# A change to a kernel

A Trainium2 kernel in raw Bass. Each change is traced through the code before it is run; then its result is given, and at the end why.

## The inputs

The reference program's inputs, by name, type and shape:

~~~text
L0_attn_x: float32 [8, 512, 128]
L0_attn_Wq: float32 [128, 128]
L0_attn_bq: float32 [128]
L0_attn_Wk: float32 [128, 128]
L0_attn_bk: float32 [128]
L0_attn_Wv: float32 [128, 128]
L0_attn_bv: float32 [128]
L0_attn_Wp: float32 [128, 128]
L0_attn_bp: float32 [128]
L0_attn_lambda_q1: float32 [8, 1, 8]
L0_attn_lambda_k1: float32 [8, 1, 8]
L0_attn_lambda_q2: float32 [8, 1, 8]
L0_attn_lambda_k2: float32 [8, 1, 8]
L0_ffn_router_weight: float32 [8, 128]
L0_ffn_ff_pre_act_weight: float32 [8, 512, 128]
L0_ffn_gate_weight: float32 [8, 512, 128]
L0_ffn_ff_post_act_weight: float32 [8, 128, 512]
L1_attn_W_K: float32 [16, 64, 128]
L1_attn_W_Q: float32 [16, 64, 128]
L1_attn_W_V: float32 [16, 64, 128]
L1_attn_W_O: float32 [128, 1024]
L1_ffn_router_w: float32 [128, 8]
L1_ffn_router_bias: float32 []
L1_ffn_gate_w: float32 [8, 128, 64]
L1_ffn_up_w: float32 [8, 128, 64]
L1_ffn_down_w: float32 [8, 64, 128]
L1_ffn_s_gate_w: float32 [128, 256]
L1_ffn_s_up_w: float32 [128, 256]
L1_ffn_s_down_w: float32 [256, 128]
~~~

## The kernel

This version passes the check below. Parts that the changes do not touch are left out, as marked.

~~~python
from collections import Counter
import numpy as np
import concourse.bass as bass
from concourse import mybir
from concourse.alu_op_type import AluOpType as ALU
F32 = mybir.dt.float32
F32R = mybir.dt.float32r
BF16 = mybir.dt.bfloat16
I32 = mybir.dt.int32
U32 = mybir.dt.uint32
ACT = mybir.ActivationFunctionType
AX = mybir.AxisListType
NB = 8
# ... lines 14 to 31 left out
UNITS = [(b, r, qb) for b in range(NB) for r in range(8) for qb in (3, 0, 2, 1)]
NU = len(UNITS)
# ... lines 34 to 76 left out
def schedule():
    units = []
    def add(kind, *key):
        units.append((kind, key))
    def quarter(Gr, kb):
        return [("scores", Gr, 4 * kb + c) for c in (1, 3, 0, 2)]
# ... lines 83 to 127 left out
    def behind(b, at):
# ... lines 129 to 164 left out
        if last:
            if at == 10:
                add("rows_at", p)
            elif at in (11, 12):
                for t in (0, 1):
                    add("scatter", p, 2 * at - 22 + t)
            elif at == 13:
                add("table", 0)
            elif at in (14, 15):
                add("weights", at - 14)
                add("rows", at - 14)
        if b > 1:
            if at == 0:
                add("rows_at", b - 2)
            if at in (4, 6, 8, 10):
                add("scatter", b - 2, at // 2 - 2)
    add("zero", 0)
    for unit in (("ln", "p", 0), ("ones_of_v",), ("apply", "p", 0), ("ln", "p", 1), ("turn", 0), ("apply", "p", 1),
                 ("q", 0), ("low", "q", 0), ("k", 0), ("low", "k", 0), ("turn", 1)):
        add(*unit)
    for m in range(8):
        add("stack", 0, m)
    add("v", 0)
    add("q", 1)
    for m in range(8, 16):
        add("stack", 0, m)
    add("low", "q", 1)
    add("consts")
    for n, more in enumerate(([("k", 1)], [("low", "k", 1)], [("v", 1), ("zero", 1)], [])):
        for unit in quarter(0, n) + more:
            add(*unit)
    add("parts", 0)
    add("shift", 0)
    add("land", 0)
    for b in range(2):
        add("bias_x", b)
    add("ones", 1)
    for n in range(4):
        for unit in quarter(1, n):
            add(*unit)
    add("lam")
    add("parts", 1)
    def order_of(Gr):
        return JS if Gr + 2 < NG else (0, 1, 2, 3)
    for Gr in range(NG):
        b, g = Gr // 4, Gr % 4
        for kb in range(4):
            before = (Gr, kb - 1) if kb else (Gr - 1, 3)
            four = quarter(Gr + 2, kb) if Gr + 2 < NG else []
            for n, j in enumerate(order_of(Gr)):
                if n == 3:
                    if before[0] >= 0:
                        for i in order_of(before[0]):
                            add("pv", *before, i)
                    if kb == 0 and Gr > 0:
                        add("take", Gr - 1)
                    for unit in beside(b, 4 * g + kb):
                        add(*unit)
                if n < 2:
                    add("exp", Gr, kb, j)
                for unit in four[n:n + 1]:
                    add(*unit)
                if n >= 2:
                    add("exp", Gr, kb, j)
            behind(b, 4 * g + kb)
            if Gr == 0 and kb == 1:
                add("late", 0)
            if Gr == 2 and kb == 1:
                add("late", 1)
    for j in order_of(NG - 1):
        add("pv", NG - 1, 3, j)
    add("take", NG - 1)
    half = [0]
    def last_batch():
        add("fin", NG - 1)
        yield
        yield from project(NB - 1)
    def qk_weights():
        for a in range(4):
            add("wqk", a)
            yield
    def capacity():
        add("weigh")
        yield
        while half[0] == 0:
            yield
# ... lines 251 to 256 stand in the diff
        add("over")
        yield
        add("spread", "more")
        yield
        add("more")
        yield
        add("tied")
        yield
        add("keep")
        yield
        for n in range(2):
            add("back", n)
            yield
        add("share")
        yield
    def returned(b):
        for t in range(4):
            for n in range(2):
                add("fetch", b, t, n)
                yield
        for t in range(4):
            add("combine", b, t)
            yield
    def prep1(b):
        add("ln", "c", b)
        yield
        add("apply", "c", b)
        yield
        add("turn1", b)
        yield
    def begin():
        yield from returned(0)
        yield from prep1(0)
        for a in range(2):
            add("heads", 0, 0, a)
            yield
    def chained(*parts):
        for p in parts:
            yield from p
    side = chained(last_batch(), route(NB - 1), table(1), qk_weights(), capacity())
    add("rows", 2)
    add("weights", 2)
    add("xturn", 0)
    for p in range(NP_):
        if p == NCH[0] + 2:
            for x in side:
                pass
            side = begin()
        add("hidden", p, 0)
        add("hidden", p, 1)
        half[0] = 0
        next(side, None)
        if p + 1 < NP_:
            add("xturn", p + 1)
        add("hidden", p, 2)
        add("hidden", p, 3)
        half[0] = 1
        if not NCH[0] + 2 <= p < NCH[0] + 9:
            next(side, None)
        if p:
            add("outward", p - 1)
        if p + 3 < NP_:
            add("rows", p + 3)
            add("weights", p + 3)
    add("outward", NP_ - 1)
    for x in side:
# ... lines 323 to 335 stand in the diff
            add("v1", b + 1, n // 2, n % 2)
    def after_round(k, b):
        if k == 2 and b + 1 < NB:
            add("ln", "c", b + 1)
        if k == 3 and b + 1 < NB:
            add("apply", "c", b + 1)
        if b > 0:
            if k == 5:
                add("ln", "d", b - 1)
            elif k == 6:
                add("apply", "d", b - 1)
            elif k == 11:
                add("likely", "d", b - 1)
                add("bias", b - 1)
# ... lines 350 to 358 stand in the diff
        yield
        add("apply", "d", NB - 1)
        yield
        add("rturn1", NB - 1)
        yield
        add("logits", "d", NB - 1)
        yield
        add("likely", "d", NB - 1)
        add("bias", NB - 1)
        add("top", "d", NB - 1)
        yield
        add("chosen", "d", NB - 1)
# ... lines 371 to 377 stand in the diff
        u, p, z = 2 * x, 2 * x - 2, (x - 3) // 2
        now, old = x < NU // 2, 0 <= p < NU
        if now:
            if k == 8 and b + 2 < NB:
                back = returned(b + 2)
            add("scores1", u)
            add("scores1", u + 1)
            add("soft", u)
            add("exp1", u, 0)
            r = 8 * b + k // 2 + 1
            if r < 8 * NB:
                add("heads", r // 8, r % 8, k % 2)
        if old:
            add("turnp", p, 0)
            add("turnp", p, 1)
        if now:
            add("exp1", u, 1)
            add("soft", u + 1)
            add("exp1", u + 1, 0)
# ... lines 397 to 405 stand in the diff
                add("v1", 0, t, 1)
        if now:
            beside_round(k, b)
        if old:
            add("turnp", p + 1, 0)
            add("turnp", p + 1, 1)
        if now:
            for _ in range(4 if x < 16 else 2):
                next(back, None)
            after_round(k, b)
    proj = last_route()
    for t in range(NT + 2):
        if t < NT:
            add("gate", t)
        if 0 <= t - 2 < NT:
            add("down", t - 2)
        if t < NT:
            add("gate2", t)
        next(proj, None)
        if 0 <= t - 1 < NT:
            add("turn4", t - 1)
        if t == 26:
            for x in proj:
                pass
    return units
def program(nc, T, out):
    order = schedule()
    def of(*kinds):
        if len(kinds) == 1:
            return [key for kind, key in order if kind == kinds[0]]
        return [(kind, *key) for kind, key in order if kind in kinds]
    PE, DVE, ACTE, POOL, SP = (Engine(e) for e in (nc.tensor, nc.vector, nc.scalar, nc.gpsimd, nc.sync))
    V, S, G, M, Q = nc.vector, nc.scalar, nc.gpsimd, nc.tensor, nc.sync
    def sb(name, shape, dt=F32):
        return nc.alloc_sbuf_tensor(name, shape, dt)
    def dram(name, shape, dt=F32):
        return nc.dram_tensor(name, shape, dt, kind="Internal").ap()
    def whole(t):
        return t[tuple(slice(None) for _ in t.shape)]
    ar1 = sb("ar1", [128, 16384])
    ar1r = nc.alloc_sbuf_tensor_at("ar1r", [128, 16384], F32R, offset=AR1_AT)
    x = sb("x", [128, NT, 128])
    identf = sb("identf", [128, 128])
    onesf = sb("onesf", [128, 128])
    ustrict = sb("ustrict", [128, 128])
    maskf = sb("maskf", [128, 512])
    mhalf = sb("mhalf", [128, 32])
    w0 = sb("w0", [128, 4, 128])
    bqk = sb("bqk", [128, 2])
    bvp = sb("bvp", [128, 2, 128])
    lam = sb("lam", [8, 4, 8])
    lamw = sb("lamw", [8, 32])
    nlv = sb("nlv", [128, 1])
    warm = sb("warm", [128, 4])
    ar2 = sb("ar2", [128, 8192])
    xn = sb("xn", [128, 4, 128])
    xnT = [sb(f"xnT{i}", [128, 512]) for i in range(2)]
    ln_sets = [[sb(f"ln_{n}{i}", [128, *d]) for n, d in (("st", (4, 6)), ("mv", (4, 2)), ("ve", (4,)), ("rs", (4,)))]
               for i in range(2)]
    bank = [nc.alloc_psum_tensor(f"bank{i}", [128, 512], F32) for i in range(4)]
    pS = [nc.alloc_psum_tensor(f"pS{i}", [128, 1024], F32) for i in range(2)]
    misc = bank[3]
    rt0 = sb("rt0", [128, E])
    cst = sb("cst", [128, 193])
    c_pass, c_row, c_p, c_seg8 = cst[:, 0:35], cst[:, 35:105], cst[:, 105:106], cst[:, 106:138]
    c_steps, c_list = (cst[:, 138:154], cst[:, 154:170]), (cst[:, 170:178], cst[:, 178:186])
    rr = sb("rr", [128, 11, NT, E])
    rd, rp, rsrt, rg, rq, rpx, rsel, rw, rpos, rf0, rf1 = (rr[:, n] for n in range(11))
    re_ = sb("re", [128, 5, E, NT])
    ewm, eg, eq, epos, etmp = (re_[:, n] for n in range(5))
    rsum = sb("rsum", [128, NT + 2, E])
    escan_ = sb("escan", [128, 256])
    escan = escan_[:, :]
    rs8 = sb("rs8", [128, 96])
    tab = sb("tab", [128, 4, NCH[0]])
    r32 = [sb(f"r32_{n}", [128, NT]) for n in range(4)]
    kw_ = [sb(f"kw{n}", [128, NT]) for n in range(2)]
    sidx = [sb(f"sidx{n}", [128, NT], U32) for n in range(2)]
    idx = [sb(f"idx{n}", [128, NT], U32) for n in range(2)]
    widx = [sb(f"widx{h}", [128, NCH[h]], U32) for h in range(2)]
# ... lines 486 to 557 left out
    for kind, key in order:
# ... lines 559 to 562 left out
        elif kind == "turn4":
            misc_uses.append(("turn4", *key))
        elif kind in BY_ACT or kind in BY_DVE:
# ... lines 566 to 632 left out
    s_v = Signal(nc, "values1", of("values"))
    s_z = Signal(nc, "z_taken", [k for k in of("values") if k[1] == 3])
    s_w1 = Signal(nc, "gates1", of("weigh1"))
# ... lines 636 to 676 left out
    def sync_program():
# ... lines 678 to 699 left out
        def qk_weights(a):
            if a == 0:
                SP.wait_ge(*low_done("k", NB - 1))
            elif a == 1:
# ... lines 704 to 757 left out
    def tensor_program():
# ... lines 759 to 806 left out
        def exp_(Gr, kb, j):
            b, i, a = Gr // 4, 2 * (Gr % 4) + j // 2, j % 2
            n, rows = s_st.no[Gr, kb, j], slice(64 * a, 64 * a + 64)
# ... lines 810 to 815 left out
            M.matmul(bST[n % 3], kst[b % 2][rows, i, 128 * kb:128 * kb + 128], qst[b % 2][rows, i, :], start=True,
                     stop=True).then_inc(*s_st.inc(Gr, kb, j))
        def pv(Gr, kb, j):
# ... lines 819 to 822 left out
            PE.wait_ge(*s_ex.at(Gr, kb, j))
            M.matmul(bO[32 * j:32 * j + 32, :], vst[b % 2][:, kb, 4 * g + j, :], pt[s_pv.no[Gr, kb, j] % NPT],
                     start=(kb == 0), stop=(kb == 3)).then_inc(*s_pv.inc(Gr, kb, j))
# ... lines 826 to 969 left out
        def values(pair, kb):
# ... lines 971 to 978 left out
            if kb == 0 and pair:
                PE.wait_ge(*s_z.at(pair - 1, 3))
            for a in range(2):
                h = 2 * r + a
                w = pT4[i][:, 3 - kb, 128 * (kb + 1):640] if a else pT4[i][:, kb, 0:128 * (4 - kb)]
                ins = M.matmul(bank[2][64 * a:64 * a + 64, 128 * kb:512], v1[b % 2][:, kb, 64 * h:64 * h + 64], w,
                               start=(kb == 0), stop=(kb == 3))
            ins.then_inc(*s_v.inc(pair, kb))
# ... lines 987 to 997 left out
        def gate(t):
# ... lines 999 to 1003 left out
            else:
                PE.wait_ge(*s_m1.at(NU - 2 + i, 1))
            M.matmul(pS[i][:, 0:512], xt, gw1[:, 0:512], start=True, stop=True)
            M.matmul(pS[i][:, 512:1024], xt, uw1[:, 0:512], start=True, stop=True).then_inc(*s_g.inc(t))
        def gate2(t):
# ... lines 1009 to 1012 left out
            else:
                PE.wait_ge(*(s_td if i else s_ta).at(NU - 1, i))
# ... lines 1015 to 1039 left out
        mine = {"turn": turn, "q": q_rows, "k": k_rows, "v": v_rows, "lam": lam_, "scores": scores, "shift": shift,
# ... lines 1041 to 1043 left out
                "scores1": scores1, "turnp": turnp, "values": values, "op1": op1, "rturn1": rturn1, "gate": gate,
# ... lines 1045 to 1048 left out
    def scalar_program():
# ... lines 1050 to 1093 left out
        def exp_(Gr, kb, j):
            n = s_st.no[Gr, kb, j]
            ACTE.wait_ge(*s_st.at(Gr, kb, j))
            S.activation(pt[n % NPT], bST[n % 3], ACT.Exp, scale=QK_SCALE).then_inc(*s_ex.inc(Gr, kb, j))
# ... lines 1098 to 1168 left out
        def values(pair, kb):
            if kb < 3:
# ... lines 1171 to 1198 left out
        mine = {"turn": turn, "q": q_rows, "k": k_rows, "lam": lam_, "zero": zero, "consts": consts, "shift": shift,
                "exp": exp_, "take": take, "at": at, "rturn": rturn, "logits": logits, "place": place,
                "xturn": xturn, "hidden": hidden, "turn1": turn1, "v1": v1_, "warm": warm_,
                "exp1": exp1, "turnp": turnp, "values": values, "rturn1": rturn1, "gate": gate,
# ... lines 1203 to 1208 left out
    def vector_program():
# ... lines 1210 to 1238 left out
        def apply_tiles(stage, b, tiles):
# ... lines 1240 to 1246 left out
            elif stage == "r":
# ... lines 1248 to 1596 left out
        def weigh1(b):
# ... lines 1598 to 1620 left out
        mine = {"ln": ln, "ln2": ln2, "apply": apply, "apply2": apply2, "ones_of_v": ones_of_v, "low": low,
# ... lines 1622 to 1627 left out
                "weigh1": weigh1, "gate2": gate2, "down": down}
# ... lines 1629 to 1631 left out
    def pool_program():
# ... lines 1633 to 1683 left out
        def stack(b, m):
# ... lines 1685 to 1689 left out
            elif b == 1:
# ... lines 1691 to 1885 left out
~~~

## The check

Each version is built for the chip and then run in the instruction-level simulator with its race detector on. The run must end, and the outputs must be finite and agree with the reference within bounds. A version can fail by a data race, a semaphore race, a deadlock, NaN or inf, wrong values, a read of memory that it has not written, or a refusal by the build. The simulator fills memory that was never written with NaN and refuses most reads of bytes that still belong to an earlier tile. The race detector takes semaphore waits and drains, with what follows from them, as order. Queue order serves between TensorE's matmuls and transposes, except in the row-tile case below; on another engine it does not order a compute instruction's write after an earlier compute instruction's read, whatever the distance. It also counts as data races, when nothing orders them, two engines on one PSUM bank and 32-partition quadrant, reads included; two matmuls from different row tiles of one tiling mode into one bank and quadrant; and two Pool instructions in which different Q7 cores both read or both write the same 16 partitions, the cores being counted from each operand's start partition. A wait on an engine's compute instruction covers its earlier compute instructions. Most reads of SBUF or PSUM bytes last written under another tensor's name are refused, padding included.

## Change 1, to the kernel above

~~~diff
--- before.py
+++ after.py
@@ -251,6 +251,7 @@
         for bit in BITS:
             add("try", bit)
             yield
+            yield
             add("spread", bit)
             yield
             add("hit", bit)
@@ -323,13 +324,13 @@
         pass
     add("warm")
     def beside_round(k, b):
-        if k == 3 and b > 0:
+        if k == 2 and b > 0:
             add("op1", b - 1)
         if k == 5 and b + 1 < NB:
             add("turn1", b + 1)
-        if k == 8 and b > 0:
+        if k == 7 and b > 0:
             add("rturn1", b - 1)
-        if k == 10 and b > 0:
+        if k == 9 and b > 0:
             add("logits", "d", b - 1)
         if k in V1_AT and b + 1 < NB:
             n = V1_AT.index(k)
@@ -350,9 +351,10 @@
                 add("top", "d", b - 1)
             elif k == 12:
                 add("chosen", "d", b - 1)
-            elif k == 13:
-                add("weigh1", b - 1)
+        if k == 1 and b > 1:
+            add("weigh1", b - 2)
     def last_route():
+        add("weigh1", NB - 2)
         add("op1", NB - 1)
         yield
         add("ln", "d", NB - 1)
@@ -371,7 +373,7 @@
         yield
         add("weigh1", NB - 1)
         yield
-    V1_AT = (6, 7, 9, 11, 12, 13, 14, 15)
+    V1_AT = (6, 8, 10, 11, 12, 13, 14, 15)
     back = returned(1)
     for x in range(NU // 2 + 5):
         b, k = x // 16, x % 16
@@ -397,9 +399,9 @@
             add("exp1", u + 1, 1)
             add("norm", u)
             add("norm", u + 1)
-        if 0 <= z < NU // 4:
-            add("values", z, 2 * ((x - 3) % 2))
-            add("values", z, 2 * ((x - 3) % 2) + 1)
+        if x % 2 and 0 <= z < NU // 4:
+            for kb in range(4):
+                add("values", z, kb)
         if x < 2:
             for t in (2 * x, 2 * x + 1):
                 add("v1", 0, t, 0)
~~~

### Trace

1. The diff, hunk by hunk.
 - `capacity`: a second `yield` after `try`. It touches only where the search units fall among `hidden`, `xturn` and `outward`.
 - `beside_round`: `op1` moves from k=3 to 2, `rturn1` from 8 to 7, `logits` from 10 to 9. This touches the order of PE, ACT and DVE work, the `misc` bank order, and the outputs of `values`.
 - `after_round`: `weigh1(b-1)` at k=13 becomes `weigh1(b-2)` at k=1 of the next batch. Signal `s_w1` is touched.
 - `last_route`: `weigh1(NB-2)` is added in front of `op1(NB-1)`.
 - `V1_AT`: k=7 becomes 8 and k=9 becomes 10.
 - `values`: all four kb go in the odd round instead of two per round. `bank[2]`, `s_v`, `s_z` and `pT4` are touched. No shape or operand changes.

2. `capacity`. Per bit there were two yields, `try | spread | hit`, and now there are three. `while half[0] == 0: yield` starts the search after `hidden(p, 3)`. Formerly each `spread` fell after `hidden(p, 1)` and each `hit` after `hidden(p, 3)`. Now bit 0 has `try` at half 1, an idle half 0, `spread` at half 1 and `hit` plus the next `try` at half 0. The next bit has the opposite halves. Does anything rely on the half? The bodies of `try`, `spread` and `hit` are left out. Their order among themselves does not change.

3. Can the longer side list run past its consumer or fail to end? At `p == NCH[0] + 2` the statement `for x in side: pass` drains it before `side = begin()`. At that point `half[0]` is 1 from the trip before, so the inner `while` cannot spin. All of `keep`, `back` and `share` therefore still come before `returned(0)`. The order question closes; the half alignment stays as a small unknown.

4. `values`, trip counts. `z = (x - 3) // 2`. Before, x=3 gave z=0 with kb 0,1 and x=4 gave z=0 with kb 2,3. Now x=1 gives z=-1 and is skipped. x=3 gives z=0 with kb 0..3, x=4 is skipped, x=5 gives z=1. A middle trip is x=67, z=32. The last is x=129, z=63, and x=131 gives 64, refused by `z < NU // 4` = 64. The loop reaches x = 132. So there are 64 pairs of four, each once, in ascending order. `of("values")` and the filter for `s_z` yield the same lists as before.

5. Are all inputs of the pulled-forward kb 2,3 issued earlier? Pair z has units 4z..4z+3. `turnp` takes p = 2x-2 and p+1, so units 4z and 4z+1 are turned at x=2z+1, and 4z+2 and 4z+3 at x=2z+2. The last, `add("turnp", p + 1, 1)`, comes before any work of x=2z+3. Even kb=0 reads `pT4[i][:, kb, 0:128 * (4 - kb)]`, 512 columns, and that read already stood at x=2z+3. So kb 2,3 need nothing later than kb 0 had. The waits in lines 971 to 978 are left out.

6. `bank[2]` reuse. `if kb == 0 and pair: PE.wait_ge(*s_z.at(pair - 1, 3))`. Pair z-1 now finishes at x=2z+1 and its take is scheduled there, ahead of x=2z+3. The wait points backwards in the schedule, so no cycle comes from it. Within a pair the bank gets `start=(kb == 0)` and then accumulation, with only these four kb between; the two `a` write partitions 0-63 and 64-127, which are different quadrants. By the Trainium skill's PSUM page `first_mm` clears the bank only for the quadrants written, so the second `a` at kb=0 leaves the first one's bits. That is unchanged.

7. Overwrite of `pT4`. Pair z+1's units 4z+4 and 4z+5 are turned at x=2z+3, pair z+2's start at x=2z+5. `values(z, 3)` used to be issued at x=2z+4 and is now at 2z+3. Its end moves away from any later overwrite.

8. `op1(b-1)` at k=2. Its last input is pair 8b-1, with `values` at x = 2(8b-1)+3 = 16b+1, k=1. In the old order kb 2,3 of that pair stood at k=2, so `op1` at k=2 would have been tight; the packed `values` make k=1 the end. For b=1: pair 7 at x=17, `op1(0)` at x=18. For b=7: pair 55 at x=113, `op1(6)` at x=114. The next pair, 8b, is taken at k=3, after `op1`, so a single output buffer would also be read first. For batch 7, pair 63 ends at x=129 and `op1(7)` waits for the final loop.

9. `op1` before `ln`. `ln("d", b-1)` stays at k=5, `apply("d")` at k=6 in `after_round`. `ln("c", b+1)` at k=2 is still added after `beside_round`, hence after `op1`. The sequence of `ln` calls is the same, so use of `ln_sets` by parity would not shift.

10. `rturn1` at k=7. `apply("d", b-1)` is added at the end of round 6, so `xs[0]` is filled one round earlier in the schedule. `turn1(b+1)` at k=5 is still in front of that `apply`. `logits` at k=9 follows `rturn1` by two rounds and `likely` at k=11 follows `logits`. Every producer stays in front of its consumer.

11. `V1_AT` keeps eight entries, so `n // 2, n % 2` still covers four tiles and two halves, all after `turn1` at k=5 and up to k=15. First use of `v1` for batch b+1 is pair 8(b+1) at k=3 of that batch. Its overwritten slot, batch b-1, was last read at k=1 of batch b. Are two `misc` users now mixed? The old order was v1 6, v1 7, rturn1 8, v1 9, logits 10; the new one is v1 6, rturn1 7, v1 8, logits 9, v1 10. Again one per round. `misc_uses` is built by `for kind, key in order`, so it follows the new order.

12. `weigh1`. The new places are b=2..7 with k=1 giving 0..5; `last_route` adds 6, then 7 at its end. Each appears once and ascending, so `of("weigh1")` and the `s_w1` values agree with execution. `chosen(b-2)` ran at k=12 of b-1, ahead of it. Could later work overwrite its inputs first? The next `logits` is at k=9, `likely` and `top` at k=11, `chosen` at k=12, all after k=1. For 6: `chosen(6)` is at k=12 of batch 7, and `logits("d", 7)` comes later in `last_route`. DVE queue order alone does not serve as order for a later write after the read; the rounds between hold many cross-engine waits, but lines 1598 to 1620 are left out.

13. Consumer of the gates. The first `next(proj, None)` is at t=0, so `weigh1(6)` is issued there. `gate2(0)` is at t=0 and the tiles of batch 6 come at t=24 or later. `weigh1(7)` keeps its number of yields and is issued at t=7, ahead of `gate2(28)` at t=28. No wait points forward.

14. Weighing. Every moved unit still follows its producers and precedes its consumers and overwriters, counts are unchanged, and the visible signals are keyed by the order itself. The riskiest new access is `op1(b-1)` at k=2 reading the last pair, and it closes by `if x % 2 and 0 <= z < NU // 4` placing all four kb at k=1. The remaining risk is an unseen hard-coded wait, or a same-engine overwrite around `weigh1` or `spread` that relied on the old neighbours; that would be a data race. The forecast is a pass.

Verdict before the run: it passes the check (chance of passing: 77 in 100).

### Result

The version passed the check.

## Why change 1 passed

A near version failed with a data race:

~~~text
RaceCondition: Single-core race (core 0)
WRITE(ar2) without proper synchronization with prior op READ(ar2) which is PE instruction #3153, but this WRITE is only synchronized with PE instructions through #3152.
Prior Instruction I-5520 :  PE Matmult wait:S[misc_by_dve]>=121 out=[dt.float32@bank3_set:[[512, 128], [1, 128]]] in=[dt.float32@wo1_set:[[1024, 128], [1, 128]], dt.float32@ar2_set:[[8192, 128], [1, 128]]] start_tensor_calc=True stop_tensor_calc=False tile_size=(128, 128) tile_position=(0, 0) 
Current Instruction I-12130 : ACT TensorCopy wait:S[values1]>=36 out=[dt.float32@ar2_set:[[8192, 128], [1, 512]]] in=[dt.float32@bank2_set:[[512, 128], [1, 512]]]  update:S[z_taken]++1
~~~

From that version to this one:

~~~diff
--- before.py
+++ after.py
@@ -325,5 +325,5 @@
     add("warm")
     def beside_round(k, b):
-        if k == 3 and b > 0:
+        if k == 2 and b > 0:
             add("op1", b - 1)
         if k == 5 and b + 1 < NB:
~~~

The place where the near version broke is the reuse of `ar2`. `op1(b-1)` must come on the PE queue after `values` of pair 8b-1 and before `values(8b, 3)`, whose take by ACT writes `ar2` again.

`if x % 2 and 0 <= z < NU // 4` puts all four kb of pair 8b-1 at k=1 and of pair 8b at k=3. `if k == 2 and b > 0:` places `op1` between them.

The near version kept k=3. In a round `values` is added before `beside_round`, so `values(8, 3)` came before `op1(0)` at x=19. With four increments a pair, `values1>=36` is pair 8, kb 3. ACT waited only for that, "only synchronized with PE instructions through #3152", while the `op1` read of `ar2` against `wo1` is #3153, very likely the next one on PE. The pair of units is inferred from these numbers.

The rule comes from the check: a wait on an engine's compute instruction covers its earlier compute instructions, not the one after. In the kernel before the change, k=3 was safe because kb 2,3 of pair 8 were added at x=20, after `op1(0)`.

On a chip. No chip run of this version is shown, and a pass in the simulator leaves that open.

The trace in hindsight. The forecast was right. Step 8 decided it: pair 7 ends at x=17, `op1(0)` stands at x=18, and pair 8 "is taken at k=3, after `op1`, so a single output buffer would also be read first". That is the reuse which the near version lost. Step 14 ranked the read of the last pair as riskiest; the near run shows the overwrite by the next pair to be the break.

Steps 2, 5 and 12 rested in part on left-out lines. For the simulator the pass settles the doubts over the bodies of `try`, `spread` and `hit` and over `weigh1`'s inputs.

To carry over. When work is packed into fewer rounds, check for each compute reader of its output on the same engine that it is queued before the producer whose semaphore releases the next overwrite, or is covered by another wait (on it or on a later compute instruction of that engine) or by a drain, since a wait on that producer does not cover what comes after it on the engine.
